# A change to a kernel

A Trainium2 kernel in Tile for eight cores. Each change is traced through the code before it is run; then its result is given, and at the end why.

## The inputs

From the reference program:

~~~python
kernel_name = 'mk_prb_d1_jaxref_r4_2f3741'
_drawn_inputs = setup_float32
def setup_float32(seed: int=0):
    np.random.seed(seed)
    _w = jnp.asarray
    def _L0_attn_setup():
        import jax, jax.numpy as jnp
        import numpy as np
        B, N, C, H = (8, 1024, 256, 16)
        D = C // H
        EPS = 1e-12
        def _l2norm(x):
            n = jnp.sqrt(jnp.sum(x * x, axis=-1, keepdims=True))
            return x / jnp.maximum(n, EPS)
        key = jax.random.key(0)
        ks = jax.random.split(key, 5)
        return {'x': jax.random.normal(ks[0], (B, N, C), dtype=jnp.float32), 'qkv_w': jax.random.normal(ks[1], (C, 3 * C), dtype=jnp.float32) * 0.02, 'qkv_b': jax.random.normal(ks[2], (3 * C,), dtype=jnp.float32) * 0.02, 'proj_w': jax.random.normal(ks[3], (C, C), dtype=jnp.float32) * 0.02, 'proj_b': jax.random.normal(ks[4], (C,), dtype=jnp.float32) * 0.02}
    _L0_attn_in = _L0_attn_setup()
    def _L0_ffn_setup():
        import jax, jax.numpy as jnp
        import numpy as np
        HIDDEN = 256
        INTER = 1024
        key = jax.random.key(0)
        k1, k2, k3, k4, k5 = jax.random.split(key, 5)
        hidden_states = jax.random.normal(k1, (4, 512, HIDDEN), dtype=jnp.float32)
        W1 = jax.random.normal(k2, (HIDDEN, INTER), dtype=jnp.float32) * (1.0 / np.sqrt(HIDDEN))
        b1 = jax.random.normal(k3, (INTER,), dtype=jnp.float32) * 0.02
        W2 = jax.random.normal(k4, (INTER, HIDDEN), dtype=jnp.float32) * (1.0 / np.sqrt(INTER))
        b2 = jax.random.normal(k5, (HIDDEN,), dtype=jnp.float32) * 0.02
        return {'hidden_states': hidden_states, 'W1': W1, 'b1': b1, 'W2': W2, 'b2': b2}
    _L0_ffn_in = _L0_ffn_setup()
    _d = {'L0_attn_x': _L0_attn_in['x'], 'L0_attn_qkv_w': _L0_attn_in['qkv_w'], 'L0_attn_qkv_b': _L0_attn_in['qkv_b'], 'L0_attn_proj_w': _L0_attn_in['proj_w'], 'L0_attn_proj_b': _L0_attn_in['proj_b'], 'L0_ffn_W1': _L0_ffn_in['W1'], 'L0_ffn_b1': _L0_ffn_in['b1'], 'L0_ffn_W2': _L0_ffn_in['W2'], 'L0_ffn_b2': _L0_ffn_in['b2']}
    _x0 = _d['L0_attn_x']
    _d['L0_attn_x'] = jax.random.normal(jax.random.fold_in(jax.random.key(0), 1), (8, 1024, 256), dtype=_x0.dtype)
    del _x0
    return _d
def setup_float32(seed=0):
    import zlib
    import numpy as np
    out = dict(_drawn_inputs(seed))
    spreads = {}
    factors = {'L0_attn_proj_b': 6.418, 'L0_ffn_b1': 8.0, 'L0_ffn_b2': 6.418}
    for name, (base, spread) in spreads.items():
        noise = np.random.default_rng([zlib.crc32(name.encode()), seed]).standard_normal(out[name].shape)
        drawn = base * np.exp(spread * noise) if base else spread * noise
        out[name] = jnp.asarray(drawn.astype(out[name].dtype))
    for name, factor in factors.items():
        out[name] = (out[name] * factor).astype(out[name].dtype)
    return out
def setup_inputs():
    return {k: jnp.asarray(v).astype(jnp.bfloat16) for k, v in setup_float32(0).items()}
~~~

## The kernel

This version passes the check below.

~~~python
import ml_dtypes
import numpy as np
import concourse.bass as bass
from concourse import mybir
from concourse.libnrt import PhysicalAddress, get_dma_mask_from_physical
from concourse.replica_groups import logical_to_physical_core_id
BF = mybir.dt.bfloat16
F32 = mybir.dt.float32
ACT = mybir.ActivationFunctionType
ALU = mybir.AluOpType
ET = mybir.EngineType
NT = 8
C = 256
GROUPS = ((0, 2), (2, 6), (6, 8))
CHUNKS = tuple((t, t + 1, t in (0, 5, 6, 7)) for t in range(NT))
ORDER = """
B1:O BN0:V AG0:V BN1:V SQ00:A RC00:V AG1:V NA00:V QB0:P:t KB0:P:q TR00:P:h SQ01:A RC01:V NA01:V
TR01:P:h TC00:A K00:P TC01:A K0:P BN3:V BN2:V AG3:V AG2:V SQ1:A BN5:V BN4:V RC1:V AG5:V KS0:A
KB1:P:q Q0:P AG4:V SQ2:A QA0:A QS0:O F00:P:k R00:A F01:P:h R01:A NA1:V NB1:V TR1:P:h F03:P:k
F04:P:t R03:A RC2:V NB2:V NA2:V TR2:P:k TC2:A TC1:V K1:P BN7:V BN6:V AG7:V AG6:V SQ3:A KR0:V
QB1:N:h Q1:P QA1:V F06:P:h R04:A RC3:V KS1:A KR1:V NB3:V NA3:V BS:O WV1:O X4:O KQ0:A KM0:O KI0:V
KH0:V F05:P:k R05:A R06:A F17:P:k F07:P:t WV0:O X0:O KQ1:A R07:A KM1:O X6:O X7:O KB2:P:h R17:A
K2:P KS2:A KB3:A:q F16:P:h TR3:P:k KI1:V TC3:V KR2:V QR0:V KH1:V F10:P:t R10:A KQ2:A KM2:O KI2:V
F14:P:k R14:A G0:P K3:P KS3:A KR3:V KH2:V X3:O R16:A QQ0:A QM0:O QI0:V KQ3:A F12:P:t F11:P:k
R11:A G1:P F15:P:q R15:A F21:P:k R21:A F13:P:h R13:A F02:P:k R02:A KM3:O KI3:V KH3:V G2:P G3:P
QS1:O QR1:V QQ1:A QB3:N:k QB2:N:h Q2:P QA2:V Q3:P QM1:V QI1:V GS:A KV:P:q R12:A YF1:P:h KVM:V
MP:P:t X5:O QS2:A QR2:V QQ2:A QA3:V X1:O QH0:O QT0:P:q YF0:P:h MC:A QC0:V YM1:P QM2:V QI2:V
YA1:V YM0:P YA0:V QS3:A QR3:V QH1:O QT1:P:q QC1:A YF2:P:t QH2:V YM2:P X2:O YA2:V YF3:P:k YM3:P
YA3:V QT2:P:t QC2:A YF4:P:k YM4:P F27:P:h YA4:V F26:P:q R26:V R27:A F22:P:h R22:A F23:P:t R23:V
QQ3:A QM3:V QI3:V QH3:V F25:P:k F24:P:k R25:A F20:P:h R20:A R24:A YF5:P:h YM5:P YA5:V QT3:P:t
QC3:A YF6:P:h YM6:P YA6:V YF70:P:q YM70:P YA70:V YF71:P:h YM71:P YA71:V
"""
def input_shard_spec():
    return {"L0_attn_x": (("core_a", "core_b", "hbm"), None, None)}
def kernel(tc, ins, outs):
    nc = tc.nc
    x = ins["L0_attn_x"]
    out = outs[0]
    xin = x[0, :, :].rearrange("(p t) c -> p t c", t=NT)
    outv = out[:, :, :].rearrange("b (p t) c -> p b t c", t=NT)
    qkv_w, qkv_b = ins["L0_attn_qkv_w"], ins["L0_attn_qkv_b"]
    wqkv_v = qkv_w[:, :].rearrange("(k p) c -> p k c", p=128)
    blk = np.kron(np.eye(8, dtype=np.float32), np.ones((16, 16), dtype=np.float32))
    mask_d = nc.inline_tensor(blk.astype(ml_dtypes.bfloat16), name="mask_tbl")
    with (
        tc.tile_pool(name="w", bufs=1) as wp,
        tc.tile_pool(name="act", bufs=1) as ap,
        tc.tile_pool(name="tmp", bufs=4) as tp,
        tc.tile_pool(name="ps2", bufs=2, space=bass.MemoryType.PSUM) as pp,
        tc.tile_pool(name="ps1", bufs=1, space=bass.MemoryType.PSUM) as pp1,
    ):
        every = ap.tile([128, 8, NT, C], BF, name="every")
        y = every[:, 0, :, :]
        with tc.collective(
            replica_groups=[list(range(8))], shared_outs=[every[:]], sems=sum(1 + s for *_, s in CHUNKS)
        ) as cc:
            xs = ap.tile([128, NT, C], BF, name="xs")
            wqk = wp.tile([128, 2, 512], BF, name="wqk")
            bqk = wp.tile([128, 512], BF, name="bqk")
            w1 = wp.tile([128, 2, 1024], BF, name="w1")
            b1 = wp.tile([128, 8], BF, name="b1")
            bpb = wp.tile([128, 2, 256], BF, name="bpb")
            wv0 = wp.tile([128, 2, 256], BF, name="wv0")
            wvl = wp.tile([128, 256], BF, name="wvl")
            mask = wp.tile([128, 128], BF, name="mask")
            w2 = wp.tile([128, 8, 256], BF, name="w2")
            wpj = wp.tile([128, 2, 256], BF, name="wpj")
            wv = wp.tile([128, 2, 256], BF, name="wv")
            wz = wp.tile([128, 512], BF, name="wz")
            ones = wp.tile([128, 128], BF, name="ones")
            eps = wp.tile([128, 1], F32, name="eps")
            zero = wp.tile([128, 1], F32, name="zero")
            warm_act = wp.tile([128, 1], F32, name="warm_act")
            ident = wp.tile([128, 128], BF, name="ident")
            b1f = wp.tile([128, 8], F32, name="b1f")
            bsum = wp.tile([128, 256], F32, name="bsum")
            xn = ap.tile([128, NT, C], BF, name="xn")
            xnT = ap.tile([128, 2, NT, 128], BF, name="xnT")
            qT = ap.tile([128, 2, NT, 128], BF, name="qT")
            hT = ap.tile([128, 8, NT, 128], BF, name="hT")
            xb = ap.tile([128, NT, C], F32, name="xb")
            M = wp.tile([128, 2, 256], BF, name="M")
            gt = pp1.tile([128, 2, 256], F32, name="gt")
            with tc.manual_schedule(engines={ET.PE, ET.Activation, ET.DVE, ET.Pool, ET.SP}):
                def bank(shape, dtype, tag):
                    pool = pp1 if tag == "t" else pp
                    return pool.tile(shape, dtype, name="ps_" + tag, tag=tag)
                def ld(dst, src):
                    nc.sync.dma_start(dst, src)
                def ldx(lo, hi):
                    ld(xs[:, lo:hi, :], xin[:, lo:hi, :])
                ldx(0, 1)
                ldx(1, 2)
                ld(bqk[:], qkv_b[0:512].unsqueeze(0).to_broadcast([128, 512]))
                ld(wqk[:], wqkv_v[:, :, 0:512])
                ldx(2, 4)
                w1_v = ins["L0_ffn_W1"][:, :].rearrange("(k p) c -> p k c", p=128)
                ldx(4, 6)
                ld(w1[:, :, 0:512], w1_v[:, :, 0:512])
                ld(w1[:, :, 512:1024], w1_v[:, :, 512:1024])
                ldx(6, 8)
                ld(
                    b1[:].rearrange("p (h k) -> p h k", h=2),
                    ins["L0_ffn_b1"][:].rearrange("(h p k) -> p h k", h=2, k=4),
                )
                ld(bpb[:, 0, :], ins["L0_attn_proj_b"][:].unsqueeze(0).to_broadcast([128, 256]))
                ld(bpb[:, 1, :], ins["L0_ffn_b2"][:].unsqueeze(0).to_broadcast([128, 256]))
                ld(wv0[:], wqkv_v[:, :, 512:768])
                ld(wvl[:], qkv_w[255:256, 512:768].to_broadcast([128, 256]))
                ld(wv[127:128, 1, :], qkv_b[512:768].unsqueeze(0))
                ld(
                    w2[:].rearrange("p (h k) c -> p h k c", h=2),
                    ins["L0_ffn_W2"][:, :].rearrange("(h p k) c -> p h k c", h=2, k=4),
                )
                ld(mask[:], mask_d[:, :])
                ld(wpj[:], ins["L0_attn_proj_w"][:, :].rearrange("(k p) c -> p k c", p=128))
                nc.vector.memset(wz[:], 0.0)
                nc.vector.memset(ones[:], 1.0 / 128.0)
                nc.vector.memset(eps[:], 1e-5)
                nc.vector.memset(zero[:], 0.0)
                nc.scalar.activation(warm_act[:], eps[:], ACT.Sqrt, bias=zero[:])
                nc.gpsimd.memset(ident[:], 1.0)
                nc.gpsimd.affine_select(
                    out=ident[:], in_=ident[:], compare_op=ALU.is_equal, fill=0.0, base=0,
                    pattern=[[-1, 128]], channel_multiplier=1,
                )
                for tag in "kkqqhh":
                    wps = bank([128, 512], F32, tag)
                    nc.tensor.matmul(wps[:], wz[:, 0:128], wz[:], start=True, stop=True)
                mv = [tp.tile([128, 2, 2], F32, name="mv") for _ in range(4)]
                rs = [tp.tile([128, 2], F32, name="rs") for _ in range(4)]
                nm = [tp.tile([128, 2], F32, name="nm") for _ in range(4)]
                sts, tps, kps, qps, qbs, sqk, sqq, kns, qns = ({} for _ in range(9))
                rks, rqs, hps, yps, misc = ({} for _ in range(5))
                q_bias = set()
                def copy(e, dst, src):
                    if e == "V":
                        nc.vector.tensor_copy(dst, src)
                    else:
                        nc.scalar.copy(dst, src)
                def heads(ap2):
                    return ap2.rearrange("p u (h d) -> p (u h) d", d=16)
                def per_head(r):
                    return r[:].unsqueeze(2).to_broadcast([128, 32, 16])
                def square(eng, out_t, in_t):
                    if eng == "A":
                        nc.scalar.activation(out_t, in_t, ACT.Square)
                    else:
                        eng = nc.vector if eng == "V" else nc.gpsimd
                        eng.tensor_tensor(out_t, in_t, in_t, op=ALU.mult)
                def op_BN(t, e):
                    sts[t] = tp.tile([128, 6], F32, name="st")
                    nc.vector.bn_stats(sts[t][:], xs[:, t, :])
                def op_AG(t, e):
                    nc.vector.bn_aggr(mv[t // 2][:, t % 2, :], sts[t][:])
                def norm_v(t, eng=nc.vector):
                    i, u = divmod(t, 2)
                    eng.tensor_scalar(
                        xn[:, t, :], xs[:, t, :], mv[i][:, u, 0:1], rs[i][:, u : u + 1],
                        op0=ALU.subtract, op1=ALU.mult,
                    )
                def op_SQ(i, e, u=slice(0, 2)):
                    nc.scalar.activation(rs[i][:, u], mv[i][:, u, 1], ACT.Sqrt, bias=eps[:])
                def op_RC(i, e, u=slice(0, 2)):
                    nc.vector.reciprocal(rs[i][:, u], rs[i][:, u])
                def op_NM(i, e):
                    nc.vector.scalar_tensor_tensor(
                        nm[i][:], mv[i][:, :, 0], -1.0, rs[i][:], op0=ALU.mult, op1=ALU.mult
                    )
                def op_NA(i, e):
                    norm_v(2 * i)
                def op_NB(i, e):
                    if e != "A":
                        norm_v(2 * i + 1, nc.vector if e == "V" else nc.gpsimd)
                    else:
                        nc.scalar.activation(
                            xn[:, 2 * i + 1, :], xs[:, 2 * i + 1, :], ACT.Identity,
                            bias=nm[i][:, 1:2], scale=rs[i][:, 1:2],
                        )
                def trans(key, src, ts, tag):
                    ps = tps[key] = bank([128, 2, 2, 128], BF, tag)
                    for u, t in enumerate(ts):
                        for k in range(2):
                            nc.tensor.transpose(
                                ps[:, k, u, :], src(t)[:, 128 * k : 128 * k + 128], ident[:]
                            )
                def op_TR(i, e, tag):
                    trans(("x", i), lambda t: xn[:, t, :], (2 * i, 2 * i + 1), tag)
                def op_TC(i, e):
                    copy(e, xnT[:, :, 2 * i : 2 * i + 2, :], tps["x", i][:])
                    nc.gpsimd.memset(xn[:, 2 * i : 2 * i + 2, 255:256], 1.0)
                def op_TR0(u, e, tag):
                    trans(("x0", u), lambda t: xn[:, t, :], (u,), tag)
                def op_TC0(u, e):
                    nc.scalar.copy(xnT[:, :, u, :], tps["x0", u][:, :, 0, :])
                    nc.gpsimd.memset(xn[:, u, 255:256], 1.0)
                def bias(ps, src, e):
                    b = src.unsqueeze(1).to_broadcast([128, 2, 256])
                    if e == "P":
                        nc.tensor.matmul(
                            ps[:], ones[:], b, start=True, stop=False, skip_group_check=True
                        )
                    else:
                        copy(e, ps[:], b)
                def op_KB(i, e, tag):
                    kps[i] = bank([128, 2, 256], F32, tag)
                    bias(kps[i], bqk[:, 256:512], e)
                def k_mm(i, u):
                    for j in range(2):
                        nc.tensor.matmul(
                            kps[i][:, u, :], xnT[:, j, 2 * i + u, :], wqk[:, j, 256:512],
                            start=False, stop=(j == 1), skip_group_check=True,
                        )
                def op_K(i, e):
                    for u in range(2):
                        k_mm(i, u)
                def op_QB(i, e, tag):
                    qps[i] = bank([128, 2, 256], F32, tag)
                    if e != "N":
                        bias(qps[i], bqk[:, 0:256], e)
                        q_bias.add(i)
                def op_Q(i, e):
                    for u in range(2):
                        for j in range(2):
                            nc.tensor.matmul(
                                qps[i][:, u, :], xnT[:, j, 2 * i + u, :], wqk[:, j, 0:256],
                                start=(j == 0 and i not in q_bias), stop=(j == 1),
                                skip_group_check=i in q_bias,
                            )
                def op_KS(i, e):
                    sqk[i] = tp.tile([128, 2, 256], BF, name="sqk")
                    square(e, sqk[i][:], kps[i][:])
                def reduce(r, sq):
                    nc.vector.tensor_reduce(
                        r[:], heads(sq[:]), axis=mybir.AxisListType.X, op=ALU.add
                    )
                def op_KR(i, e):
                    rks[i] = tp.tile([128, 32], F32, name="rk")
                    reduce(rks[i], sqk[i])
                def op_KQ(i, e):
                    nc.scalar.activation(rks[i][:], rks[i][:], ACT.Sqrt, bias=zero[:])
                def op_KM(i, e):
                    eng = nc.vector if e == "V" else nc.gpsimd
                    eng.tensor_scalar_max(rks[i][:], rks[i][:], 1e-12)
                def op_KI(i, e):
                    nc.vector.reciprocal(rks[i][:], rks[i][:])
                def op_KH(i, e):
                    kns[i] = tp.tile([128, 2, 256], BF, name="kn")
                    nc.vector.tensor_tensor(
                        heads(kns[i][:]), heads(kps[i][:]), per_head(rks[i]), op=ALU.mult
                    )
                def op_G(i, e):
                    for u in range(2):
                        t = 2 * i + u
                        for j in range(2):
                            nc.tensor.matmul(
                                gt[:, j, :], xn[:, t, 128 * j : 128 * j + 128], kns[i][:, u, :],
                                start=(t == 0 and j == 0), stop=(t == NT - 1),
                                skip_group_check=True,
                            )
                def op_QA(i, e):
                    qbs[i] = tp.tile([128, 2, 256], BF, name="qb")
                    if i in q_bias:
                        copy(e, qbs[i][:], qps[i][:])
                        return
                    nc.vector.tensor_tensor(
                        qbs[i][:], qps[i][:], bqk[:, 0:256].unsqueeze(1).to_broadcast([128, 2, 256]),
                        op=ALU.add,
                    )
                def op_QS(i, e):
                    sqq[i] = tp.tile([128, 2, 256], BF, name="sqq")
                    square(e, sqq[i][:], qbs[i][:])
                def op_QR(i, e):
                    rqs[i] = tp.tile([128, 32], F32, name="rq")
                    reduce(rqs[i], sqq[i])
                def op_QQ(i, e):
                    nc.scalar.activation(rqs[i][:], rqs[i][:], ACT.Sqrt, bias=zero[:])
                def op_QM(i, e):
                    eng = nc.vector if e == "V" else nc.gpsimd
                    eng.tensor_scalar_max(rqs[i][:], rqs[i][:], 1e-12)
                def op_QI(i, e):
                    nc.vector.reciprocal(rqs[i][:], rqs[i][:])
                def op_QH(i, e):
                    qns[i] = tp.tile([128, 2, 256], BF, name="qn")
                    eng = nc.vector if e == "V" else nc.gpsimd
                    eng.tensor_tensor(
                        heads(qns[i][:]), heads(qbs[i][:]), per_head(rqs[i]), op=ALU.mult
                    )
                def op_QT(i, e, tag):
                    trans(("q", i), lambda u: qns[i][:, u, :], (0, 1), tag)
                def op_QC(i, e):
                    copy(e, qT[:, :, 2 * i : 2 * i + 2, :], tps["q", i][:])
                def op_F(n, e, tag):
                    g, k = divmod(n, 10)
                    lo, hi = GROUPS[g]
                    h = hps[n] = bank([128, 4, 128], F32, tag)
                    for j in range(2):
                        nc.tensor.matmul(
                            h[:, 0 : hi - lo, :].rearrange("p a b -> p (a b)"),
                            w1[:, j, 512 * (k // 4) + k % 4 : 512 * (k // 4) + 512 : 4],
                            xnT[:, j, lo:hi, :].rearrange("p a b -> p (a b)"),
                            start=j == 0, stop=j == 1,
                        )
                def op_R(n, e):
                    g, k = divmod(n, 10)
                    lo, hi = GROUPS[g]
                    if e == "V":
                        nc.vector.tensor_scalar(
                            hT[:, k, lo:hi, :], hps[n][:, 0 : hi - lo, :], b1f[:, k : k + 1], 0.0,
                            op0=ALU.add, op1=ALU.max,
                        )
                    else:
                        nc.scalar.activation(
                            hT[:, k, lo:hi, :], hps[n][:, 0 : hi - lo, :], ACT.Relu,
                            bias=b1f[:, k : k + 1],
                        )
                def op_B(_, e):
                    nc.gpsimd.tensor_copy(b1f[:], b1[:])
                def op_BS(_, e):
                    nc.gpsimd.tensor_tensor(bsum[:], bpb[:, 0, :], bpb[:, 1, :], op=ALU.add)
                def op_WV(j, e):
                    n = 128 - j
                    nc.gpsimd.tensor_tensor(wv[:n, j, :], wv0[:n, j, :], wvl[:n], op=ALU.subtract)
                def op_X(t, e):
                    nc.gpsimd.tensor_tensor(xb[:, t, :], xs[:, t, :], bsum[:], op=ALU.add)
                def op_GS(_, e):
                    gs = misc["gs"] = wp.tile([128, 2, 256], BF, name="gs")
                    copy(e, gs[:], gt[:])
                def op_KV(_, e, tag):
                    kvp = misc["kvp"] = bank([128, 2, 128], F32, tag)
                    gs = misc["gs"]
                    for a in range(2):
                        for j in range(2):
                            nc.tensor.matmul(
                                kvp[:, a, :], wv[:, j, 128 * a : 128 * a + 128],
                                gs[:, j, 128 * a : 128 * a + 128], start=j == 0, stop=j == 1,
                            )
                def op_KVM(_, e):
                    kvs = misc["kvs"] = wp.tile([128, 2, 128], BF, name="kvs")
                    nc.vector.tensor_tensor(
                        kvs[:], misc["kvp"][:], mask[:].unsqueeze(1).to_broadcast([128, 2, 128]),
                        op=ALU.mult,
                    )
                def op_MP(_, e, tag):
                    mp = misc["mp"] = bank([128, 2, 256], F32, tag)
                    for a in range(2):
                        nc.tensor.matmul(
                            mp[:, a, :], misc["kvs"][:, a, :], wpj[:, a, :], start=True, stop=True
                        )
                def op_MC(_, e):
                    copy(e, M[:], misc["mp"][:])
                def cols(n):
                    return (n, slice(0, 256)) if n < 8 else (7, slice(128 * (n - 70), 128 * (n - 69)))
                def op_YF(n, e, tag):
                    t, cs = cols(n)
                    yp = yps[n] = bank([128, cs.stop - cs.start], F32, tag)
                    for k in range(8):
                        nc.tensor.matmul(
                            yp[:], hT[:, k, t, :], w2[:, k, cs], start=k == 0, stop=False
                        )
                def op_YM(n, e):
                    t, cs = cols(n)
                    for a in range(2):
                        nc.tensor.matmul(
                            yps[n][:], qT[:, a, t, :], M[:, a, cs], start=False, stop=a == 1
                        )
                def op_YA(n, e):
                    t, cs = cols(n)
                    nc.vector.tensor_tensor(y[:, t, cs], yps[n][:], xb[:, t, cs], op=ALU.add)
                fns = {
                    "BN": op_BN, "AG": op_AG, "SQ": op_SQ, "RC": op_RC, "NM": op_NM, "NA": op_NA,
                    "NB": op_NB, "TR": op_TR, "TC": op_TC, "KB": op_KB, "K": op_K, "Q": op_Q, "QB": op_QB,
                    "KS": op_KS, "KR": op_KR, "KQ": op_KQ, "KM": op_KM, "KI": op_KI, "KH": op_KH,
                    "G": op_G, "QA": op_QA, "QS": op_QS, "QR": op_QR, "QQ": op_QQ, "QM": op_QM,
                    "QI": op_QI, "QH": op_QH, "QT": op_QT, "QC": op_QC, "F": op_F, "R": op_R,
                    "B": op_B, "BS": op_BS, "WV": op_WV, "X": op_X, "GS": op_GS, "KV": op_KV,
                    "KVM": op_KVM, "MP": op_MP, "MC": op_MC, "YF": op_YF, "YM": op_YM,
                    "YA": op_YA,
                }
                single = {
                    "SQ": lambda u, e: op_SQ(0, e, slice(u, u + 1)),
                    "RC": lambda u, e: op_RC(0, e, slice(u, u + 1)),
                    "NA": lambda u, e: norm_v(u),
                    "TR": op_TR0, "TC": op_TC0,
                }
                for item in ORDER.split():
                    name, e, *tag = item.split(":")
                    kind = name.rstrip("0123456789")
                    idx = name[len(kind) :]
                    if kind == "K" and idx in ("00", "0"):
                        k_mm(0, 0 if idx == "00" else 1)
                    elif kind in single and len(idx) == 2:
                        single[kind](int(idx[1]), e, *tag)
                    else:
                        fns[kind](int(idx or 0), e, *tag)
            for arm in tc.SwitchCoreId([ET.Pool, ET.SP], n=128):
                rank = arm.logical % 8
                root = logical_to_physical_core_id(arm.logical - rank, arm.node_id_4, trn_type="TRN2")
                pa = PhysicalAddress.from_phys(root)
                sems = iter(cc.sems)
                if rank:
                    half = rank // 4
                    mask_e = get_dma_mask_from_physical(arm.pa.phys, root)
                    for lo, hi, split in CHUNKS:
                        sem = [next(sems) for _ in range(1 + split)][half * split]
                        cc.remote_dma(
                            every[:, rank, lo:hi, :], y[:, lo:hi, :],
                            remote_sem=sem, pid=pa.pnc,
                            routing_id=pa.rid, dma_engine_mask=mask_e,
                        )
                    continue
                cc.wait_entry_barrier(synchronizes=[every[:, 1, :, :]])
                inc = [0, 0]
                for r in range(1, 8):
                    src = logical_to_physical_core_id(
                        arm.logical + r, arm.node_id_4, trn_type="TRN2"
                    )
                    inc[r // 4] += get_dma_mask_from_physical(src, root).bit_count()
                for lo, hi, split in CHUNKS:
                    if hi == NT:
                        parts = ((0, 1, 0), (1, 4, inc[0]), (4, 8, inc[1]))
                    elif split:
                        parts = ((0, 4, inc[0]), (4, 8, inc[1]))
                    else:
                        parts = ((0, 8, sum(inc)),)
                    for r0, r1, n in parts:
                        if n:
                            cc.wait_inc(
                                next(sems), n,
                                acquire=[every[:, max(r0, 1) : r1, lo:hi, :]],
                            )
                        nc.sync.dma_start(
                            outv[:, r0:r1, lo:hi, :], every[:, r0:r1, lo:hi, :]
                        )
~~~

## The check

Each version is built for the chip and then run in the instruction-level simulator with its race detector on. The run must end, and the outputs must be finite and agree with the reference within bounds. A version can fail by a data race, a semaphore race, a deadlock, NaN or inf, wrong values, a read of memory that it has not written, or a refusal by the build. The simulator fills memory that was never written with NaN and refuses most reads of bytes that still belong to an earlier tile. Tile gives a tile its slot at its first write; tiles of one tag take their slots in the order in which the code first writes them, while other ready work may be reordered; a deadlock over slots is found when the kernel is built.

## Change 1, to the kernel above

~~~diff
--- before.py
+++ after.py
@@ -11,24 +11,26 @@
 ET = mybir.EngineType
 NT = 8
 C = 256
-GROUPS = ((0, 2), (2, 6), (6, 8))
+GROUPS = ((0, 2), (2, 5), (5, 7), (7, 8))
 CHUNKS = tuple((t, t + 1, t in (0, 5, 6, 7)) for t in range(NT))
 ORDER = """
-B1:O BN0:V AG0:V BN1:V SQ00:A RC00:V AG1:V NA00:V QB0:P:t KB0:P:q TR00:P:h SQ01:A RC01:V NA01:V
-TR01:P:h TC00:A K00:P TC01:A K0:P BN3:V BN2:V AG3:V AG2:V SQ1:A BN5:V BN4:V RC1:V AG5:V KS0:A
-KB1:P:q Q0:P AG4:V SQ2:A QA0:A QS0:O F00:P:k R00:A F01:P:h R01:A NA1:V NB1:V TR1:P:h F03:P:k
-F04:P:t R03:A RC2:V NB2:V NA2:V TR2:P:k TC2:A TC1:V K1:P BN7:V BN6:V AG7:V AG6:V SQ3:A KR0:V
-QB1:N:h Q1:P QA1:V F06:P:h R04:A RC3:V KS1:A KR1:V NB3:V NA3:V BS:O WV1:O X4:O KQ0:A KM0:O KI0:V
-KH0:V F05:P:k R05:A R06:A F17:P:k F07:P:t WV0:O X0:O KQ1:A R07:A KM1:O X6:O X7:O KB2:P:h R17:A
-K2:P KS2:A KB3:A:q F16:P:h TR3:P:k KI1:V TC3:V KR2:V QR0:V KH1:V F10:P:t R10:A KQ2:A KM2:O KI2:V
-F14:P:k R14:A G0:P K3:P KS3:A KR3:V KH2:V X3:O R16:A QQ0:A QM0:O QI0:V KQ3:A F12:P:t F11:P:k
-R11:A G1:P F15:P:q R15:A F21:P:k R21:A F13:P:h R13:A F02:P:k R02:A KM3:O KI3:V KH3:V G2:P G3:P
-QS1:O QR1:V QQ1:A QB3:N:k QB2:N:h Q2:P QA2:V Q3:P QM1:V QI1:V GS:A KV:P:q R12:A YF1:P:h KVM:V
-MP:P:t X5:O QS2:A QR2:V QQ2:A QA3:V X1:O QH0:O QT0:P:q YF0:P:h MC:A QC0:V YM1:P QM2:V QI2:V
-YA1:V YM0:P YA0:V QS3:A QR3:V QH1:O QT1:P:q QC1:A YF2:P:t QH2:V YM2:P X2:O YA2:V YF3:P:k YM3:P
-YA3:V QT2:P:t QC2:A YF4:P:k YM4:P F27:P:h YA4:V F26:P:q R26:V R27:A F22:P:h R22:A F23:P:t R23:V
-QQ3:A QM3:V QI3:V QH3:V F25:P:k F24:P:k R25:A F20:P:h R20:A R24:A YF5:P:h YM5:P YA5:V QT3:P:t
-QC3:A YF6:P:h YM6:P YA6:V YF70:P:q YM70:P YA70:V YF71:P:h YM71:P YA71:V
+KB0:P:k BN0:V AG0:V SQ00:A BN1:V AG1:V SQ01:A RC00:V NA00:V QB0:P:h TR00:P:q TC00:A RC01:V
+NA01:V TR01:P:t TC01:A BN3:V BN2:V AG3:V AG2:V SQ1:A BN5:V BN4:V KB2:P:k K00:P K0:P KS0:A RC1:V
+AG5:V AG4:V SQ2:A Q0:P QA0:A B1:O F01:P:h R01:A NB1:V NA1:V TR1:P:q F07:P:q R07:A KR0:V RC2:V
+F02:P:t R02:A F00:P:h R00:A KQ0:A F06:P:h R06:A TC1:V F14:P:q F10:P:q BN6:V BN7:V AG6:V AG7:V
+SQ3:A NA2:V R10:V R14:A BS:O NB2:O RC3:V KM0:O KI0:V X5:O QB1:N:t Q1:P QA1:V NB3:O NA3:V KH0:V
+TR2:P:h TC2:A KB1:P:h K1:P KS1:A KR1:V F16:P:q R16:A K2:P KS2:A F05:P:q R05:A TR3:P:t TC3:V
+KR2:V QS0:O QR0:V KQ1:A KB3:A:k KM1:O KI1:V KH1:V F13:P:q R13:A G0:P F04:P:q F12:P:h X4:O WV1:O
+KQ2:A KM2:O X3:O X1:O X2:O X0:O WV0:O KI2:V R04:A K3:P KS3:A KR3:V KH2:V F17:P:q F21:P:t R21:A
+R12:A KQ3:A KM3:V QQ0:A QM0:V KI3:V QI0:V QH0:O KH3:V R17:A F03:P:q F15:P:h G1:P QB2:N:h Q2:P
+QA2:V QS1:A QR1:V QS2:V G2:P R15:A R03:A F35:P:q R35:A QB3:N:k F23:P:t Q3:P G3:P GS:A R23:A
+YF0:P:h QQ1:A QR2:V KV:P:q KVM:V X6:O QM1:O QT0:P:k QC0:A F24:P:h X7:O QA3:V QI1:V QH1:O QQ2:A
+QM2:V QI2:V QH2:O F11:P:t R11:V MP:P:q YF1:P:q MC:A YM1:P YA1:V YM0:P YA0:V QT1:P:k QC1:A R24:A
+QS3:V QR3:V QQ3:A YF2:P:t YM2:P YA2:V YF3:P:h YM3:P F20:P:h F30:P:k R20:A R30:A QM3:V YA3:V
+F27:P:q R27:A QI3:V QH3:V F26:P:t R26:V F22:P:k QT2:P:h F33:P:k F25:P:q R33:V R22:V YF4:P:q
+QC2:A YM4:P YA4:V F31:P:h R31:V R25:A YF5:P:k YM5:P YA5:V F37:P:q R37:A F32:P:t R32:A F34:P:k
+F36:P:q R36:A R34:A QT3:P:h QC3:V YF6:P:h YM6:P YA6:V YF71:P:k YM71:P YA71:V YF70:P:k YM70:P
+YA70:V
 """
 def input_shard_spec():
     return {"L0_attn_x": (("core_a", "core_b", "hbm"), None, None)}
~~~

### Trace

1. The diff has two hunks of data and no new function.
 - `GROUPS` goes from three spans to four: (0,2), (2,5), (5,7), (7,8). This touches `op_F` and `op_R`: the span of `xnT` read, the columns of the PSUM tile used, and the span of `hT` written.
 - `ORDER` is rewritten. This touches the order on PE, Activation, DVE and Pool, and the tags k, q, h (two banks each) and t (one bank). It adds the names F30 to F37 and R30 to R37.
 - CHUNKS, the semaphores, the loads and the transfer code are unchanged.

2. Shapes of the new groups. The PSUM tile is `bank([128, 4, 128], F32, tag)`, 512 fp32, one bank of 2 KiB. Group widths are 2, 3, 2 and 1 tiles, so the matmul writes 256, 384, 256 or 128 columns, all at most 512. `op_R` reads `hps[n][:, 0 : hi - lo, :]`, exactly the columns written. n = 37 gives `divmod(37, 10)` = (3, 7), and GROUPS[3] exists. No operand goes out of bounds here.

3. Coverage of `hT`. Group 0 has R01, 07, 02, 00, 06, 05, 04, 03; group 1 has R10, 14, 16, 13, 12, 17, 15, 11; group 2 has R21, 23, 24, 20, 27, 26, 22, 25; group 3 has R35, 30, 33, 31, 37, 32, 36, 34. All eight k appear in each.
 YF0 comes after R03. YF2 comes after R11. YF5 comes after R25. YF71 and YF70 come after R34. The reads of `hT` find every slice written.

4. Slots: can an allocation wait on a tile whose last reader stands later in ORDER?
 - k: kps0 is free at KH0, before KB3. kps2 is free at KH2 and kps3 at KH3, both before QB3. QB3 is free at QA3 and QT0 at QC0, before QT1. F22 and F33 live together and their readers precede YF5.
 - q: TR00 is freed by TC00, TR1 by TC1, F07 by R07. F14 and F10 hold both banks until R10 and R14, which stand before F16. F17 is freed before F03. MP and YF1 live together, and so do F25 and YF4, with R25 and YA4 before F37.
 - h: kps1 stays until KH1, before F12. F15 and QB2 are both read before F24. YF0 and F24 are freed before YF3 and F20, and those before QT2.
 - t: TR01/TC01, F02/R02, QB1/QA1, TR3/TC3, F21/R21, F23/R23, F11/R11, YF2/YA2, F26/R26, F32/R32 alternate.
 Each wait points backward in ORDER, so no cycle forms. In the SBUF pool with `bufs=4`, `st` is the only tag used more than four times; BN5 is the fifth, and AG0 already stands before it.

5. KB3 is still an Activation copy, now into tag k. Does the following `start=False` matmul find its bits set? The Trainium skill (PSUM) states that a ScalarE write leaves `has_written` alone and a matmul without `first_mm` adds only where the bit is set. Both k banks last held kps0 or kps2, whose bias matmul wrote all 512 columns with `start=True`, and the K matmuls followed with `start=False`. Every column keeps its bit, so the seed is added to.

6. Other producers. `B1:O` stands before R01. `BS:O` precedes X5. WV1 and WV0 precede KV. QC0 precedes YM1 and YM0, QC1 precedes YM2, and QC2 precedes YM4. MC precedes YM1. All eight X precede the YA that reads them. RC00 and RC01 follow SQ00 and SQ01. These names have writers first.

7. Reads of `xnT` by F, first trip. F01 is n = 1, group (0, 2): `xnT[:, j, lo:hi, :]` is tiles 0 and 1, written by TC00 and TC01, both earlier. F07, F02, F00 and F06 read the same two. This closes.

8. Middle trip: F14, directly after `TC1:V`. n = 14 gives g = 1, k = 4 and (lo, hi) = (2, 5). The read is `xnT[:, j, 2:5, :]`, tiles 2, 3 and 4. TC1 runs `copy(e, xnT[:, :, 2 * i : 2 * i + 2, :], ...)` with i = 1, tiles 2 and 3. Who writes tile 4? TC2, tiles 4 and 5. In ORDER the sequence is `TC1:V F14:P:q F10:P:q BN6:V ... NA2:V R10:V R14:A ... NB2:O ... TR2:P:h TC2:A`. TC2 stands well after F14 and F10, and even its source `xn` tile 4 (`NA2:V`) is normalised after them.

9. Could something reorder this into safety? Dependencies follow the order in which the code issues accesses, and ORDER is walked once under `manual_schedule` with PE among its engines. F14 precedes TR2 on PE and TR2 feeds TC2, so TC2 cannot come before F14. The later write is only held behind the read. No other line writes `xnT`, and it has `bufs=1` with one allocation, so tile 4 holds nothing written on any schedule.

10. Last trips. F16 is the next group-1 matmul and follows TC2. F21 reads tiles 5 and 6, after TC2 and TC3 (`TR3:P:t TC3:V`). F35 reads tile 7, after TC3. Only F14 and F10 read early. Their results would go through R14 and R10 into `hT[:, 4, 2:5]` and `hT[:, 0, 2:5]`, and tile 4 of those feeds YF4.

11. Weighing. Slots, bank shapes, accumulate bits and the other producers close. The fault in step 8 is certain on every schedule: the PE streams `xnT` tile 4 before its only writer. The unwritten bytes are NaN, so NaN would follow in `hps`, but the read itself comes first. The forecast is a refused read of never-written SBUF, at F14.

Verdict before the run: it reads memory that it has not written, or goes out of bounds (chance of passing: 3 in 100).

### Result

The version read memory that it had not written, or went out of bounds.

~~~text
concourse.bass_interp.WorkerFailure: Worker process crashed during simulation: 1 (exit code 1), 2 (exit code 1), 3 (exit code 1), 4 (exit code 1), 5 (exit code 1), 6 (exit code 1), 7 (exit code 1), 8 (exit code 1)
Worker 1 raised RuntimeError: Attempt to read data for sbuf tensor xnT_134 (id: 28) accessed memory that's partially uninitialized
(The other workers' errors are in this exception's `raised`, and on stderr.)
~~~

## Trying a fix

Steps 8 and 9 found this fault: `xnT_134` in worker 1's message is likely the `xnT` tile, partly unwritten when F14 streams tile 4. F14 and F10 must follow `TC2:A`, and R10 and R14 must follow them, still before F16 takes a q bank.

~~~diff
--- before.py
+++ after.py
@@ -18,7 +18,7 @@
 NA01:V TR01:P:t TC01:A BN3:V BN2:V AG3:V AG2:V SQ1:A BN5:V BN4:V KB2:P:k K00:P K0:P KS0:A RC1:V
 AG5:V AG4:V SQ2:A Q0:P QA0:A B1:O F01:P:h R01:A NB1:V NA1:V TR1:P:q F07:P:q R07:A KR0:V RC2:V
-F02:P:t R02:A F00:P:h R00:A KQ0:A F06:P:h R06:A TC1:V F14:P:q F10:P:q BN6:V BN7:V AG6:V AG7:V
-SQ3:A NA2:V R10:V R14:A BS:O NB2:O RC3:V KM0:O KI0:V X5:O QB1:N:t Q1:P QA1:V NB3:O NA3:V KH0:V
-TR2:P:h TC2:A KB1:P:h K1:P KS1:A KR1:V F16:P:q R16:A K2:P KS2:A F05:P:q R05:A TR3:P:t TC3:V
+F02:P:t R02:A F00:P:h R00:A KQ0:A F06:P:h R06:A TC1:V BN6:V BN7:V AG6:V AG7:V
+SQ3:A NA2:V BS:O NB2:O RC3:V KM0:O KI0:V X5:O QB1:N:t Q1:P QA1:V NB3:O NA3:V KH0:V
+TR2:P:h TC2:A F14:P:q F10:P:q R10:V R14:A KB1:P:h K1:P KS1:A KR1:V F16:P:q R16:A K2:P KS2:A F05:P:q R05:A TR3:P:t TC3:V
 KR2:V QS0:O QR0:V KQ1:A KB3:A:k KM1:O KI1:V KH1:V F13:P:q R13:A G0:P F04:P:q F12:P:h X4:O WV1:O
 KQ2:A KM2:O X3:O X1:O X2:O X0:O WV0:O KI2:V R04:A K3:P KS3:A KR3:V KH2:V F17:P:q F21:P:t R21:A
~~~

TC1 and TC2 now write tiles 2 to 5 before F14 and F10 read tiles 2 to 4. The q allocation order stays TR1, F07, F14, F10, F16, F05; TC1 and R07 free the two banks, and R14 and R10 free them again before F16 and F05. The moved evacuations add no backward wait. The remaining risk is a second fault in the rewritten ORDER that the refused read hid; the other producers and slots check out. Chance of passing: 91 in 100.

The patched version passed the check.

The run confirms that the refused read is gone and that nothing it hid fails the check; the patched version was not run on a chip. The patch cures the fault and gives up the early places of F14 and F10, and of R10 and R14. "still before F16 takes a q bank" asks too much: F16 needs only one of the two banks that R14 and R10 free. Moving NA2, NB2, TR2 and TC2 ahead of F14 is another mend, not run.

## Why change 1 failed

The deciding rule comes from the stated check: bytes never written may as a rule not be read, so every tile in a matmul's span needs its copy earlier in the order. Before the change, the first group-1 item, `F17:P:k`, stood behind both `TC2:A` and `TC1:V`, which together wrote its whole span (2, 6), and the first group-2 item, `F21:P:k`, stood behind `TC3:V`.

On a chip, by the code, the PE would consume whatever bytes lie there, and `hT[:, 4, 4, :]` and `hT[:, 0, 4, :]` would feed wrong values to YF4 (not run).

The trace in hindsight. The forecast was right, and step 8 decided it. Step 9 is false in "No other line writes `xnT`": `op_TC0` has `nc.scalar.copy(xnT[:, :, u, :], ...)`, as step 7 itself uses; it writes only tiles 0 and 1, so tile 4 still has one writer, TC2. Step 1 is false in "two hunks": the diff prints one, with two edits. Step 9's order on the PE leans on what `manual_schedule` does, whose code is not printed; the results agree with it. The patched version keeps the four groups, the order in which each tag is allocated and `KB3:A:k`, and it passed, so the conclusions of steps 4 and 5 are borne out: that no slot cycle forms, at the build, and that the Activation seed is added to, in the simulator.

To carry over. When a change regroups the tiles that one matmul reads or moves that matmul in a hand-written order, list every tile index of its span and find the copy that writes each one earlier in the order.
